# A change to a kernel

A Trainium2 kernel in raw Bass. Each change is traced through the code before it is run; then its result is given, and at the end why.

## The inputs

The reference program's inputs, by name, type and shape:

~~~text
x: float32 [6250, 256]
src: int32 [206250]
dst: int32 [206250]
L0_gnn_W: float32 [256, 256]
L0_gnn_att_src: float32 [4, 64]
L0_gnn_att_dst: float32 [4, 64]
L0_gnn_bias: float32 [256]
L0_ffn_ln_w: float32 [256]
L0_ffn_ln_b: float32 [256]
L0_ffn_W: float32 [256, 256]
L0_ffn_b: float32 [256]
~~~

## The kernel

This version passes the check below. Parts that the changes do not touch are left out, as marked.

~~~python
import concourse.bass as bass
from concourse import mybir
from contextlib import ExitStack
F32 = mybir.dt.float32
I32 = mybir.dt.int32
U32 = mybir.dt.uint32
ALU = mybir.AluOpType
ACT = mybir.ActivationFunctionType
AX = mybir.AxisListType
N, C, H, HID = 6250, 256, 4, 64
E_IN = 206250
P = 128
NT = -(-N // P)
NX = NT + NT % 2
TAIL = N - (NT - 1) * P
NODES = NX * P
ZROW = NT * P
ROW = C + H
T = 8
BE = P * T
NB = -(-E_IN // BE)
# ... lines 22 to 27 stand in the diff
assert E_IN % EL == 0
EC = E_IN // EL
NEG = -1.0e30
SLOPE = 0.2
EPS = 1e-5
ITERS = 30
CH = 2
NC = NX // CH
U = 5
assert NC % U == 0
HS = 100.0
class Chain:
    def __init__(self, eng, sem, done=0):
        self.eng, self.sem, self.base, self.n, self.reg = eng, sem, done, 0, 0
    def add(self, ins):
        self.n += 1
        return ins.then_inc(self.sem, 1)
    def wait(self):
        self.eng.wait_ge(self.sem, self.reg + (self.base + self.n))
def turns(eng, count, body, chain=None, written=1):
    for i in range(written):
        start = chain.n if chain else 0
        body(i)
    if chain:
        per = chain.n - start
        chain.base, chain.n = chain.base + chain.n, 0
    with eng.Fori(written, count) as i:
        if chain:
            chain.reg = (i - written) * per
        body(i)
    if chain:
        assert chain.n == per
        chain.base, chain.n, chain.reg = chain.base + per * (count - written), 0, 0
def wait_count(eng, sem, count):
    if isinstance(count, int) and count <= 0:
# ... lines 63 to 69 stand in the diff
    agg = nc.dram_tensor("agg", (NT * P, ROW), F32).ap()
    with ExitStack() as ctx:
# ... lines 72 to 78 stand in the diff
            head_reset=sb("head_reset", [P, T]),
            half_neg=sb("half_neg", [P, NX]),
            bst=sb("bst", [P, NX, 6]),
            mv=sb("mv", [P, NX, 2]),
            ve=sb("ve", [P, NX]),
            rstd=sb("rstd", [P, NX]),
            nmr=sb("nmr", [P, NX]),
# ... lines 86 to 92 stand in the diff
        )
# ... lines 94 to 126 stand in the diff
        fWs = sb("fWs", [P, 2, C])
        fWr = sb("fWr", [P, 2, C])
        lnwb = sb("lnwb", [P, C])
        lnbb = sb("lnbb", [P, C])
        fbc = sb("fbc", [P, 2])
# ... lines 132 to 140 left out
        ps_b = pb("ps_b")
        ps_mk = pb("ps_mk")
        s_in = sem("s_in")
        s_pads = sem("s_pads")
        s_iota = sem("s_iota")
# ... lines 146 to 152 stand in the diff
        s_rstd = sem("s_rstd")
        s_xn = sem("s_xn")
        s_xt = sem("s_xt")
        s_xtc = sem("s_xtc")
# ... lines 157 to 164 left out
        with nc.Block() as block:
            @block.sync
            def _(sp):
                sp.wait_ge(s_pads, 1)
                sp.dma_start(X[:, 0:NT - 1, :], x[0:(NT - 1) * P, :].rearrange("(t p) c -> p t c", p=P)).then_inc(s_in, 16)
                sp.dma_start(X[0:TAIL, NT - 1, :], x[(NT - 1) * P:N, :]).then_inc(s_in, 16)
# ... lines 171 to 181 stand in the diff
                        sp.nop(nofuse=True)
                        sp.dma_start(haug[bass.ds((i * TURN + u) * P, P), :], hrow[:, u, 0:ROW]).then_inc(s_hst[u], 16)
                        sp.dma_start(anode[bass.ds((i * TURN + u) * P, P), :], hrow[:, u, ROW:ROW + H]).then_inc(s_hst[u], 16)
# ... lines 185 to 191 stand in the diff
                act.dma_start(fWs[:, :, :], fW.rearrange("(k p) n -> p k n", p=P)).then_inc(s_in, 16)
                act.dma_start(attb[:, 0, :], att_src.rearrange("h f -> (h f)").partition_broadcast(P)).then_inc(s_in, 16)
                act.dma_start(attb[:, 1, :], att_dst.rearrange("h f -> (h f)").partition_broadcast(P)).then_inc(s_in, 16)
                act.dma_start(lnwb[:, :], ln_w.partition_broadcast(P)).then_inc(s_in, 16)
                act.dma_start(lnbb[:, :], ln_b.partition_broadcast(P)).then_inc(s_in, 16)
# ... lines 197 to 205 stand in the diff
                        wait_count(act, s_xt, i * TURN + (u + 1) - TURN)
                        act.nop(nofuse=True)
                        nc.scalar.activation(xn[:, u, :], X[:, bass.ds(i * TURN + u, 1), :], ACT.Identity,
                                             scale=rstd[:, bass.ds(i * TURN + u, 1)],
                                             bias=nmr[:, bass.ds(i * TURN + u, 1)]).then_inc(s_xn, 1)
                turns(act, NX // TURN, normalise)
            @block.gpsimd
            def _(pool):
                ch = Chain(pool, s_pprep)
                nc.gpsimd.memset(X[:, NT - 1:NX, :], 0.0)
                nc.gpsimd.memset(padsrc[:, :], 0)
# ... lines 217 to 219 left out
                nc.gpsimd.iota(iota_i[:, :], pattern=[[1, STEPS]], base=0, channel_multiplier=0)
# ... lines 221 to 223 left out
                ch.add(nc.gpsimd.memset(half_neg[:, :], -0.5))
                ch.wait()
                pool.wait_ge(s_stats, 1)
                ch.add(nc.gpsimd.tensor_tensor(rstd[:, :], ve[:, :], half_neg[:, :], ALU.pow))
                ch.wait()
                ch.add(nc.gpsimd.tensor_tensor(nmr[:, :], rstd[:, :], mv[:, :, 0], ALU.mult))
                ch.wait()
                nc.gpsimd.tensor_scalar(nmr[:, :], nmr[:, :], -1.0, None, ALU.mult).then_inc(s_rstd, 1)
            @block.vector
            def _(dve):
# ... lines 234 to 236 left out
                v.tensor_copy(iota_k[:, :], iota_i[:, :])
                v.memset(head_reset[:, :], 0.0)
                v.memset(key[:, :], 1.0e9)
                ch.add(v.tensor_copy(part[:, :], part_i[:, :]))
                ch.wait()
# ... lines 242 to 248 stand in the diff
                ch.add(last)
                ch.wait()
                for t in range(NX):
                    last = v.bn_aggr(mv[:, t, :], bst[:, t, :])
# ... lines 253 to 264 stand in the diff
                for k in range(2):
                    for a in range(2):
                        last = v.tensor_tensor(wprod[:, k, a, :], W[:, k, 0:C], attb[:, a, :], ALU.mult)
                ch.add(last)
                ch.wait()
                for k in range(2):
                    for a in range(2):
                        last = v.tensor_reduce(W[:, k, C + a * H:C + (a + 1) * H],
                                               wprod[:, k, a, :].rearrange("p (h f) -> p h f", h=H),
                                               axis=AX.X, op=ALU.add)
                last.then_inc(s_wf, 1)
                dve.wait_ge(s_wf, 1)
                for k in range(2):
                    v.tensor_tensor(fWr[:, k, :], fWs[:, k, :], lnwb[:, :], ALU.mult)
                    last = v.tensor_tensor(wprod[:, k, 0, :], fWs[:, k, :], lnbb[:, :], ALU.mult)
                ch.add(last)
                ch.wait()
                v.tensor_reduce(rowmean[:, :], fWr[:, :, :], axis=AX.X, op=ALU.add)
                ch.add(v.tensor_reduce(bcol[:, :], wprod[:, :, 0, :], axis=AX.X, op=ALU.add))
                ch.wait()
                v.tensor_scalar(rowmean[:, :], rowmean[:, :], 1.0 / C, None, ALU.mult)
                ch.add(v.tensor_tensor(bcol[:, :], bcol[:, :], fbc[:, :], ALU.add))
                ch.wait()
                for k in range(2):
                    v.tensor_scalar(fWr[:, k, :], fWr[:, k, :], rowmean[:, k:k + 1], None, ALU.subtract)
                    last = v.tensor_scalar(bdiag[:, k, :], ident[:, :], bcol[:, k:k + 1], HS, ALU.mult, ALU.mult)
                last.then_inc(s_wf, 1)
                dve.wait_ge(s_mk, 1)
                ch.add(v.tensor_copy(m_k[:, :], ps_mk[:, 0:STEPS]))
                ch.wait()
                ch.add(v.tensor_tensor(d_k[:, :], iota_k[:, :], m_k[:, :], ALU.subtract))
                ch.wait()
                v.tensor_scalar(base_k[:, :], d_k[:, :], float(P), None, ALU.mult)
                v.memset(first_k[:, 0:1], 1.0)
                ch.add(v.tensor_tensor(first_k[:, 1:], d_k[:, 1:], d_k[:, 0:STEPS - 1], ALU.subtract))
# ... lines 300 to 305 stand in the diff
                ch.wait()
                ch.add(v.tensor_scalar(tab_f[:, 2, :], tab_f[:, 2, :], float(ZROW), 0.0, ALU.add, ALU.max))
# ... lines 308 to 314 stand in the diff
                v.tensor_copy(b100[:, :], ps_b[:, 0:C])
                def copy_rows(i):
                    for u in range(TURN):
                        dve.wait_ge(s_xt, i * TURN + (u + 1))
# ... lines 319 to 321 left out
                        wait_count(dve, s_hst[u], i * 32)
                        v.tensor_copy(hrow[:, u, :], ps_h[u][:, 0:C + 2 * H]).then_inc(s_hrow, 1)
                turns(dve, NX // TURN, copy_rows)
            @block.tensor
# ... lines 326 to 331 stand in the diff
                pe.wait_ge(s_wf, 2)
                for a in range(2):
                    for k in range(2):
                        nc.tensor.transpose(ps_wt[a][:, k * P:(k + 1) * P], fWr[:, k, a * P:(a + 1) * P], ident[:, :])
                for k in range(2):
                    last = mm(ps_b[:, k * P:(k + 1) * P], ones[:, :], bdiag[:, k, :], start=True, stop=True)
                last.then_inc(s_wt, 1)
                def project(i):
                    for u in range(TURN):
                        pe.wait_ge(s_xn, i * TURN + (u + 1))
                        for k in range(2):
                            last = nc.tensor.transpose(ps_xt[u][:, k * P:(k + 1) * P], xn[:, u, k * P:(k + 1) * P], ident[:, :])
                        last.then_inc(s_xt, 1)
                    for u in range(TURN):
                        pe.wait_ge(s_xtc, i * TURN + (u + 1))
                        wait_count(pe, s_hrow, i * TURN + (u + 1) - TURN)
                        for k in range(2):
                            last = mm(ps_h[u][:, 0:C + 2 * H], xT[:, u, k, :], W[:, k, :], start=(k == 0), stop=(k == 1))
                        last.then_inc(s_h, 1)
                turns(pe, NX // TURN, project)
# ... lines 352 to 366 stand in the diff
        tr = sb("tr", [P, R, 2 * H])
        rel = sb("rel", [P, R, T])
        fadd = sb("fadd", [P, R, H * T])
        onehot_b = sb("onehot_b", [P, R, T, P], BF16)
        onehot = sb("onehot", [P, R, T, P])
        onehotT = sb("onehotT", [P, R, T, P])
        ident_b = sb("ident_b", [P, P], BF16)
        sv = sb("sv", [P, R, H * T])
# ... lines 375 to 386 left out
        scaled = sb("scaled", [P, R, ROW])
        ez = sb("ez", [P, R, T, H])
        lz = sb("lz", [P, R, T, H])
        el = sb("el", [P, R, T, H])
        TH = T // 2
        ps_ot = [pb(f"ps_ot{i}", TH * P, BF16) for i in range(2)]
        ps_tr = pb("ps_tr")
        ps_in = pb("ps_in")
        ps_mn = pb("ps_mn")
        ps_ex = pb("ps_ex")
# ... lines 397 to 405 stand in the diff
        s_onehotf = sem("s_onehotf")
        s_ot = sem("s_ot")
        s_otc = sem("s_otc")
        s_tr = sem("s_tr")
# ... lines 410 to 420 left out
        s_w = sem("s_w")
        s_msg = sem("s_msg")
        s_sum = sem("s_sum")
        s_acc = sem("s_acc")
        s_datt = sem("s_datt")
        TURNS = STEPS // R
        def back(i, u, lag):
            if u >= lag:
                return i, u - lag
            return (i - 1, u - lag + R) if not (isinstance(i, int) and i == 0) else None
        def schedule(stages):
            def body(i):
                for u in range(R):
                    for stage, lag in stages:
                        at = back(i, u, lag)
                        if at:
                            stage(*at)
            return body
        def drain(stages, first=0):
            for extra in range(max(lag for _, lag in stages)):
                for stage, lag in stages:
                    if lag > extra:
                        k = STEPS + extra - lag
                        stage(k // R, k % R)
        with nc.Block() as block:
            @block.sync
            def _(sp):
                def load(i, u):
                    k = i * R + u
                    wait_count(sp, s_acc, k + 1 - R)
                    sp.nop(nofuse=True)
# ... lines 452 to 458 stand in the diff
                    sp.dma_start(selfr[:, u, :], haug[bass.ds(zb, P), :]).then_inc(s_ld[u], 16)
                    sp.dma_start(an[:, u, :], anode[bass.ds(nb, P), :]).then_inc(s_ld[u], 16)
                def store(i, u):
                    k = i * R + u
                    sp.wait_ge(s_acc, k + 1)
                    sp.nop(nofuse=True)
# ... lines 465 to 468 left out
                    sp.nop(nofuse=True)
                    nb = sp.value_load(tab_i[0:1, 1, bass.ds(k, 1)], min_val=0, max_val=(NT - 1) * P)
                    sp.dma_start(agg[bass.ds(nb, P), :], acc[:, u, :]).then_inc(s_st[u], 16)
                stages = [(load, 0), (store, LAG)]
                turns(sp, TURNS, schedule(stages), written=2)
                drain(stages)
                for u in range(R):
# ... lines 476 to 490 stand in the diff
                    act.wait_ge(s_trT, i * R + (u + 1))
                    nc.scalar.activation(ffT[:, :], ps_tr[0:H, P:2 * P], ACT.Copy).then_inc(s_ffT, 1)
                def onehots(i, u):
                    k = i * R + u
                    act.wait_ge(s_onehot, k + 1)
                    nc.scalar.activation(onehot[:, u, :, :], onehot_b[:, u, :, :], ACT.Copy).then_inc(s_onehotf, 1)
                    act.wait_ge(s_ot, k + 1)
                    for b in range(2):
                        last = nc.scalar.activation(onehotT[:, u, b * TH:(b + 1) * TH, :],
                                                    ps_ot[b][:, :].rearrange("p (t e) -> p t e", e=P), ACT.Copy)
                    last.then_inc(s_otc, 1)
                def rescale(i, u):
                    act.wait_ge(s_dal, i * R + (u + 1))
# ... lines 504 to 510 stand in the diff
            @block.vector
            def _(dve):
                ch = Chain(dve, s_datt)
                v = nc.vector
                v.memset(run[:, :], NEG)
                v.memset(mx[:, R - 1, :, :], 0.0)
                v.tensor_copy(ident_b[:, :], ident[:, :]).then_inc(s_identb, 1)
                ch.add(v.memset(acc[:, R - 1, :], 0.0))
                ch.wait()
                def one_hots(i, u):
                    k = i * R + u
                    dve.wait_ge(s_ld[u], (i + 1) * (16 * LOADS))
                    ch.add(v.tensor_scalar(rel[:, u, :], dw[:, u, 1:T + 1], base_k[:, bass.ds(k, 1)], None, ALU.subtract))
                    v.tensor_tensor(neq[:, u, :], dw[:, u, 1:T + 2], dw[:, u, 0:T + 1], ALU.not_equal)
                    ch.add(v.tensor_scalar(ff[:, u, :], dw[:, u, 1:T + 1], dw[:, u, 0:1], NEG, ALU.not_equal, ALU.mult))
                    v.tensor_scalar(tr[:, u, H:2 * H], dw[:, u, T:T + 1].to_broadcast([P, H]), dw[:, u, 0:1], NEG,
                                    ALU.not_equal, ALU.mult)
                    ch.wait()
                    v.tensor_tensor(onehot_b[:, u, :, :], rel[:, u, :].unsqueeze(2).to_broadcast([P, T, P]),
                                    iota_k[:, 0:P].unsqueeze(1).to_broadcast([P, T, P]),
                                    ALU.is_equal).then_inc(s_onehot, 1)
                    v.scalar_tensor_tensor(out=fadd[:, u, :].rearrange("p (h t) -> p h t", h=H),
                                           in0=neq[:, u, 0:T].unsqueeze(1).to_broadcast([P, H, T]),
                                           scalar=NEG, in1=head_reset[:, :].unsqueeze(1).to_broadcast([P, H, T]),
# ... lines 535 to 543 stand in the diff
                    v.tensor_copy(tr[:, u, 0:H], seg[:, u, :].rearrange("p (h t) -> p h t", h=H)[:, :, T - 1]).then_inc(s_tr, 1)
                def over_partitions(i, u):
                    dve.wait_ge(s_ffT, i * R + (u + 1))
                    v.tensor_tensor_scan(run[:, 1:P + 1], ffT[:, :], ps_tr[0:H, 0:P], NEG,
                                         ALU.add, ALU.max).then_inc(s_run, 1)
                def segment_ends(i, u):
                    dve.wait_ge(s_enter, i * R + (u + 1))
                    ch.add(v.tensor_tensor(ent[:, u, :, :], ff[:, u, :].unsqueeze(1).to_broadcast([P, H, T]),
                                           ps_in[:, 0:H].unsqueeze(2).to_broadcast([P, H, T]), ALU.add))
# ... lines 553 to 556 left out
                    v.tensor_tensor(lastmax[:, u, :, 0:H], full[:, u, :, :].rearrange("p h t -> p t h"),
                                    lastmax[:, u, :, H].unsqueeze(2).to_broadcast([P, T, H]),
                                    ALU.mult).then_inc(s_lastmax, 1)
                def node_max(i, u):
# ... lines 561 to 563 left out
                    ch.add(v.tensor_scalar(absent[:, u:u + 1], ps_mn[:, H:H + 1], -1.0, -NEG, ALU.add, ALU.mult))
                    ch.add(v.scalar_tensor_tensor(out=mx[:, u, 0, :], in0=mx[:, prev, 1, :], scalar=keep_k[:, bass.ds(k, 1)],
                                                  in1=selfr[:, u, C:ROW], op0=ALU.mult, op1=ALU.add))
# ... lines 567 to 571 left out
                    ch.add(v.tensor_tensor(zz[:, u, :, :], mx[:, u, :, :],
                                           an[:, u, :].unsqueeze(1).to_broadcast([P, 2, H]), ALU.add))
                    ch.wait()
                    v.scalar_tensor_tensor(out=nodev[:, u, 0:2, :], in0=zz[:, u, :, :], scalar=SLOPE, in1=zz[:, u, :, :],
                                           op0=ALU.mult, op1=ALU.max).then_inc(s_nodev, 1)
                    dve.wait_ge(s_nodev, k + 1)
                    v.tensor_tensor(dal[:, u, :], nodev[:, u, 0, :], nodev[:, u, 1, :], ALU.subtract).then_inc(s_dal, 1)
# ... lines 579 to 585 stand in the diff
                    ch.wait()
                    ch.add(v.tensor_tensor(ez[:, u, :, :], lz[:, u, :, :], exv[:, :, 0, :], ALU.subtract))
                    ch.wait()
# ... lines 589 to 598 stand in the diff
                    prev = (u - 1) % R
                    keep, first = keep_k[:, bass.ds(k, 1)], first_k[:, bass.ds(k, 1)]
                    wait_count(dve, s_acc, k)
                    v.scalar_tensor_tensor(out=scaled[:, u, 0:C], in0=acc[:, prev, 0:C], scalar=keep,
                                           in1=selfr[:, u, 0:C], op0=ALU.mult, op1=ALU.add)
                    ch.add(v.tensor_scalar(scaled[:, u, C:ROW], acc[:, prev, C:ROW], keep, first, ALU.mult, ALU.add))
                    dve.wait_ge(s_alpha, k + 1)
                    dve.nop(nofuse=True)
                    ch.wait()
                    v.tensor_tensor(scaled[:, u, 0:C].rearrange("p (h f) -> p h f", h=H),
                                    scaled[:, u, 0:C].rearrange("p (h f) -> p h f", h=H),
                                    alpha[:, u, :].unsqueeze(2).to_broadcast([P, H, HID]), ALU.mult)
                    ch.add(v.tensor_tensor(scaled[:, u, C:ROW], scaled[:, u, C:ROW], alpha[:, u, :], ALU.mult))
                def running_sums(i, u):
                    k = i * R + u
                    dve.wait_ge(s_sum, k + 1)
                    wait_count(dve, s_st[u], i * 16)
                    dve.nop(nofuse=True)
                    ch.wait()
                    v.tensor_tensor(acc[:, u, :], scaled[:, u, :], ps_sum[u % SB][:, 0:ROW], ALU.add).then_inc(s_acc, 1)
                stages = [(segment_max, 1), (segment_ends, 2), (running_sums, 4), (messages(0), 3),
                          (over_partitions, 1), (one_hots, 0), (node_max, 2), (messages(1), 3), (rescaled, 3), (logits, 2)]
                turns(dve, TURNS, schedule(stages), ch, written=2)
                drain(stages)
            @block.tensor
            def _(pe):
                mm, xp = nc.tensor.matmul, nc.tensor.transpose
                def transposed_onehots(i, u):
# ... lines 627 to 629 left out
                    for t in range(T):
                        last = xp(ps_ot[t // TH][:, (t % TH) * P:(t % TH + 1) * P], onehot_b[:, u, t, :], ident_b[:, :])
                    last.then_inc(s_ot, 1)
                def last_values(i, u):
# ... lines 634 to 636 left out
                    xp(ps_tr[0:H, 0:P], tr[:, u, 0:H], ident[:, :])
                    xp(ps_tr[0:H, P:2 * P], tr[:, u, H:2 * H], ident[:, :]).then_inc(s_trT, 1)
                def entering(i, u):
# ... lines 640 to 642 left out
                    mm(ps_in[:, 0:H], run[:, 0:P], ident[0:H, 0:H], start=True, stop=True).then_inc(s_enter, 1)
                def block_max(i, u):
# ... lines 645 to 648 left out
                    for t in range(T):
                        last = mm(ps_mn[:, 0:H + 1], onehot[:, u, t, :], lastmax[:, u, t, :], start=(t == 0), stop=(t == T - 1))
                    last.then_inc(s_mn, 1)
                def at_edges(i, u):
# ... lines 653 to 656 left out
                    for t in range(T):
                        last = mm(ps_ex[:, t * 2 * H:(t + 1) * 2 * H], onehotT[:, u, t, :],
                                  nodev[:, u, 1:3, :].rearrange("p j h -> p (j h)"), start=True, stop=True)
                    last.then_inc(s_ex, 1)
                def sums(b):
                    def half(i, u):
                        k = i * R + u
                        if b == 0:
# ... lines 665 to 671 stand in the diff
                    return half
                pe.wait_ge(s_identb, 1)
                stages = [(last_values, 1), (block_max, 2), (sums(0), 3), (entering, 1), (transposed_onehots, 0),
# ... lines 675 to 688 stand in the diff
        th = sb("th", [P, U, CH * C])
        h1 = sb("h1", [P, U, CH * C])
        h2 = sb("h2", [P, U, CH * C])
        h2T = sb("h2T", [P, U, CH * C])
# ... lines 693 to 707 left out
        s_silu = sem("s_silu")
        s_ve = sem("s_ve")
        s_r = sem("s_r")
        s_xp = sem("s_xp")
# ... lines 712 to 717 stand in the diff
        s_out = sem("s_out")
        TURNS = NC // U
        ALL = ITERS * NC
        def chunk_rows(ap, j):
            return ap[:, bass.ds(j * CH, CH), :].rearrange("p a c -> p (a c)")
        def iterate(eng, turn):
            turn(0, 0)
            turn(U, U)
            with eng.Fori(2, TURNS) as b:
                turn(b * U, b * U)
            with eng.Fori(1, ITERS) as it:
                with eng.Fori(0, TURNS) as b:
                    turn(it * NC + b * U, b * U)
# ... lines 731 to 736 stand in the diff
                sp.dma_start(den[:, :, :], agg[:, C:ROW].rearrange("(t p) h -> p t h", p=P)).then_inc(s_den, 16)
                sp.wait_ge(s_fin, 1)
                sp.dma_start(out[0:(NT - 1) * P, :].rearrange("(t p) c -> p t c", p=P), X[:, 0:NT - 1, :]).then_inc(s_out, 16)
                sp.dma_start(out[(NT - 1) * P:N, :], X[0:TAIL, NT - 1, :]).then_inc(s_out, 16)
                sp.wait_ge(s_out, 32)
# ... lines 742 to 747 stand in the diff
                nc.gpsimd.tensor_tensor(nmr[:, :], rstd[:, :], mv[:, :, 0], ALU.mult).then_inc(s_x1root, 1)
                def turn(q0, j0):
                    for u in range(U):
                        q = q0 + u
                        pool.wait_ge(s_tanh, q + 1)
                        wait_count(pool, s_silu, q + 1 - U)
                        pool.nop(nofuse=True)
                        nc.gpsimd.tensor_tensor(h1[:, u, :], chunk_rows(Hs, j0 + u), th[:, u, :], ALU.add).then_inc(s_add, 1)
                        if not (isinstance(q, int) and q < 3):
                            root(q - 3, (u - 3) % U)
                def root(q, u):
                    pool.wait_ge(s_ve, q + 1)
                    pool.wait_ge(s_aff, q + (NC + 1 - U))
                    nc.gpsimd.tensor_tensor(r100[:, u, :], cve[:, u, :], half_neg[:, 0:CH], ALU.pow).then_inc(s_r, 1)
# ... lines 762 to 765 left out
            def _(act):
# ... lines 767 to 775 left out
                def turn(q0, j0):
                    for u in range(U):
# ... lines 778 to 780 left out
                        act.nop(nofuse=True)
                        nc.scalar.activation(th[:, u, :], chunk_rows(Hs, j0 + u), ACT.Tanh, scale=1.0 / HS).then_inc(s_tanh, 1)
                        if not (isinstance(q, int) and q < 1):
                            silu(q - 1, (u - 1) % U)
                        if not (isinstance(q, int) and q < 3):
# ... lines 786 to 791 left out
            def _(dve):
                ch = Chain(dve, s_dffn)
                v = nc.vector
                v.memset(Hs[:, NT:NX, :], 0.0)
                dve.wait_ge(s_den, 16)
# ... lines 797 to 802 stand in the diff
                    ch.add(v.tensor_tensor(hs, hs, rd.to_broadcast([P, QT * H, HID]), ALU.mult))
                ch.wait()
                for b in range(NT // QT):
                    hs = Hs[:, b * QT:(b + 1) * QT, :]
                    ch.add(v.tensor_tensor(hs, hs, gbb[:, :].unsqueeze(1).to_broadcast([P, QT, C]), ALU.add))
                ch.wait()
                for b in range(NT // QT):
                    xs = X[:, b * QT:(b + 1) * QT, :].rearrange("p t c -> p (t c)")
# ... lines 811 to 813 left out
                for t in range(NX):
                    last = v.bn_stats(bst[:, t, :], X[:, t, :])
                ch.add(last)
                ch.wait()
                for t in range(NX):
                    last = v.bn_aggr(mv[:, t, :], bst[:, t, :])
                ch.add(last)
                ch.wait()
                v.tensor_scalar(ve[:, :], mv[:, :, 1], EPS, None, ALU.add).then_inc(s_x1var, 1)
                dve.wait_ge(s_x1root, 1)
                v.tensor_scalar(nmr[:, :], nmr[:, :], -HS, None, ALU.mult)
                ch.add(v.tensor_scalar(rstd[:, :], rstd[:, :], HS, None, ALU.mult))
                ch.wait()
                for j in range(NC):
                    for a in range(CH):
                        t = j * CH + a
                        last = v.tensor_scalar(Hs[:, t, :], X[:, t, :], rstd[:, t:t + 1], nmr[:, t:t + 1], ALU.mult, ALU.add)
                    last.then_inc(s_aff, 1)
                def stats(q, u):
# ... lines 833 to 837 left out
                    dve.nop(nofuse=True)
# ... lines 839 to 843 left out
                    v.tensor_scalar(cve[:, u, :], cmv[:, u, :, 1], EPS, 1.0 / (HS * HS), ALU.add, ALU.mult).then_inc(s_ve, 1)
                def affine(q, j, u):
                    dve.wait_ge(s_prod, q + 1)
                    dve.wait_ge(s_r, q + 1)
                    for a in range(CH):
                        last = v.scalar_tensor_tensor(out=Hs[:, bass.ds(j * CH + a, 1), :].rearrange("p a c -> p (a c)"),
                                                      in0=ps_g[u][:, a * C:(a + 1) * C],
                                                      scalar=r100[:, u, a:a + 1], in1=b100[:, :], op0=ALU.mult, op1=ALU.add)
# ... lines 852 to 861 left out
                with dve.Fori(1, TURNS) as b:
                    turn(b * U, b * U)
                with dve.Fori(1, ITERS - 1) as it:
                    with dve.Fori(0, TURNS) as b:
                        turn(it * NC + b * U, b * U)
                with dve.Fori(0, TURNS - 1) as b:
# ... lines 868 to 870 left out
                for b in range(NT // QT):
                    xs = X[:, b * QT:(b + 1) * QT, :].rearrange("p t c -> p (t c)")
                    hs = Hs[:, b * QT:(b + 1) * QT, :].rearrange("p t c -> p (t c)")
                    last = v.scalar_tensor_tensor(out=xs, in0=hs, scalar=1.0 / HS, in1=xs, op0=ALU.mult, op1=ALU.add)
                last.then_inc(s_fin, 1)
            @block.tensor
            def _(pe):
                def transposes(q, u):
                    pe.wait_ge(s_silu, q + 1)
                    wait_count(pe, s_h2T, q + 1 - XD[u])
                    for n in range(CH * 2):
                        last = nc.tensor.transpose(ps_x[XB[u]][:, n * P:(n + 1) * P], h2[:, u, n * P:(n + 1) * P], ident[:, :])
# ... lines 883 to 891 left out
                def turn(q0, j0):
                    for u in range(U):
                        q = q0 + u
                        transposes(q, u)
                        if not (isinstance(q, int) and q < 2):
# ... lines 897 to 900 left out
def kernel(x, src, dst, L0_gnn_W, L0_gnn_att_src, L0_gnn_att_dst, L0_gnn_bias,
# ... lines 902 to 905 left out
    arrays = {
        "x": x, "src": src, "dst": dst, "gnn_W": L0_gnn_W, "att_src": L0_gnn_att_src,
# ... lines 908 to 913 left out
    args = [nc.dram_tensor(n, a.shape, mybir.dt.from_np(a.dtype), kind="ExternalInput").ap() for n, a in arrays.items()]
    out = nc.dram_tensor("out", (N, C), F32, kind="ExternalOutput").ap()
    build(nc, *args, out)
    return run_bass_kernel_spmd(nc, [arrays], core_ids=[0]).results[0]["out"]
~~~

## The check

Each version is built for the chip and then run in the instruction-level simulator with its race detector on. The run must end, and the outputs must be finite and agree with the reference within bounds. A version can fail by a data race, a semaphore race, a deadlock, NaN or inf, wrong values, a read of memory that it has not written, or a refusal by the build. The simulator fills memory that was never written with NaN and refuses most reads of bytes that still belong to an earlier tile.

## Change 1, to the kernel above

~~~diff
--- before.py
+++ after.py
@@ -22,6 +22,8 @@
 EPAD = NB * BE
 STEPS = NB - 1 + NT
 R = 5
+RG = 8
+GB = -(-NB // RG) * RG
 assert STEPS % R == 0
 LAG = R
 EL = 125
@@ -63,7 +65,7 @@
         return
     eng.wait_ge(sem, count)
 def build(nc, x, src, dst, gW, att_src, att_dst, gbias, ln_w, ln_b, fW, fb, out):
-    srcp = nc.dram_tensor("srcp", (EPAD,), U32).ap()
+    srcp = nc.dram_tensor("srcp", (GB * BE,), U32).ap()
     dstp = nc.dram_tensor("dstp", (EPAD + 8,), F32).ap()
     haug = nc.dram_tensor("haug", (NODES, ROW), F32).ap()
     anode = nc.dram_tensor("anode", (NODES, H), F32).ap()
@@ -72,7 +74,6 @@
         sb = lambda name, shape, dt=F32: ctx.enter_context(nc.sbuf_tensor(name, shape, dt))
         sem = lambda name: ctx.enter_context(nc.semaphore(name))
         res = dict(
-            X=sb("X", [P, NX, C]),
             ident=sb("ident", [P, P]),
             iota_k=sb("iota_k", [P, STEPS]),
             is_last_lane=sb("is_last_lane", [P, T]),
@@ -86,7 +87,9 @@
             base_k=sb("base_k", [P, STEPS]),
             first_k=sb("first_k", [P, STEPS]),
             keep_k=sb("keep_k", [P, STEPS]),
-            tab_i=sb("tab_i", [1, 3, STEPS], I32),
+            tab_i=sb("tab_i", [1, 5, STEPS], I32),
+            free_i=sb("free_i", [1, NB - 1], I32),
+            idx_all=sb("idx_all", [P, GB, T], U32),
             WT=sb("WT", [P, 2, C]),
             b100=sb("b100", [P, C]),
             gbb=sb("gbb", [P, C]),
@@ -94,33 +97,39 @@
         done = prepare(nc, sem, res, x, src, dst, gW, att_src, att_dst, gbias, ln_w, ln_b, fW, fb,
                        srcp, dstp, haug, anode)
         attend(nc, sem, res, srcp, dstp, haug, anode, agg)
-        scan_ffn(nc, sem, res, agg, out)
+        scan_ffn(nc, sem, res, x, agg, out)
 def prepare(nc, sem, res, x, src, dst, gW, att_src, att_dst, gbias, ln_w, ln_b, fW, fb,
             srcp, dstp, haug, anode):
-    X, ident, iota_k, mv, rstd, nmr, ve = (res[n] for n in ("X", "ident", "iota_k", "mv", "rstd", "nmr", "ve"))
+    ident, iota_k, mv, rstd, nmr, ve = (res[n] for n in ("ident", "iota_k", "mv", "rstd", "nmr", "ve"))
     bst, half_neg, is_last_lane, head_reset = (res[n] for n in ("bst", "half_neg", "is_last_lane", "head_reset"))
     base_k, first_k, keep_k, tab_i = (res[n] for n in ("base_k", "first_k", "keep_k", "tab_i"))
     WT, b100, gbb = res["WT"], res["b100"], res["gbb"]
+    free_i, idx_all = res["free_i"], res["idx_all"]
     MB = NB - 1 - P
     with ExitStack() as ctx:
         sb = lambda name, shape, dt=F32: ctx.enter_context(nc.sbuf_tensor(name, shape, dt))
         pb = lambda name: ctx.enter_context(nc.psum_tensor(name, [P, 512], F32))
+        X = sb("X", [P, NX, C])
         ones = sb("ones", [P, P])
         iota_i = sb("iota_i", [P, STEPS], I32)
         part_i = sb("part_i", [P, 1], I32)
         part = sb("part", [P, 1])
         lane_i = sb("lane_i", [P, T], I32)
-        key_i = sb("key_i", [P, 2], I32)
-        key_t = sb("key_t", [P, 2], I32)
+        end_i = sb("end_i", [1, NB - 1], I32)
+        end_t = sb("end_t", [1, NB - 1], I32)
+        end_f = sb("end_f", [1, NB - 1])
+        zero_f = sb("zero_f", [1, NB - 1])
+        end_m = sb("end_m", [1, NB - 1])
+        keyrow = sb("keyrow", [1, NB - 1])
         key = sb("key", [P, 2])
         keycmp = sb("keycmp", [P, 2, STEPS])
         m_k = sb("m_k", [P, STEPS])
         d_k = sb("d_k", [P, STEPS])
-        tab_f = sb("tab_f", [1, 3, STEPS])
+        tab_f = sb("tab_f", [1, 4, STEPS])
         dst_i = sb("dst_i", [P, EC], I32)
         dst_f = sb("dst_f", [P, EC])
         padrow = sb("padrow", [1, EPAD + 8 - E_IN])
-        padsrc = sb("padsrc", [1, EPAD - E_IN], U32)
+        padsrc = sb("padsrc", [1, GB * BE - E_IN], U32)
         W = sb("W", [P, 2, C + 2 * H])
         attb = sb("attb", [P, 2, C])
         wprod = sb("wprod", [P, 2, 2, C])
@@ -146,7 +155,10 @@
         s_ones = sem("s_ones")
         s_dstf = sem("s_dstf")
         s_edges = sem("s_edges")
+        s_keyrow = sem("s_keyrow")
+        s_keycol = sem("s_keycol")
         s_keycmp = sem("s_keycmp")
+        s_idx = sem("s_idx")
         s_mk = sem("s_mk")
         s_tab = sem("s_tab")
         s_stats = sem("s_stats")
@@ -171,11 +183,13 @@
                 sp.dma_start(dst_i[0:EL, :], dst.rearrange("(p c) -> p c", c=EC)).then_inc(s_in, 16)
                 sp.dma_start(srcp[0:E_IN].rearrange("(p c) -> p c", c=EC),
                              src.rearrange("(p c) -> p c", c=EC)).then_inc(s_edges, 16)
-                sp.dma_start(srcp[E_IN:EPAD].rearrange("(a n) -> a n", a=1), padsrc[:, :]).then_inc(s_edges, 16)
+                sp.dma_start(srcp[E_IN:GB * BE].rearrange("(a n) -> a n", a=1), padsrc[:, :]).then_inc(s_edges, 16)
                 sp.dma_start(dstp[0:1].rearrange("(a n) -> a n", a=1), padrow[:, 0:1]).then_inc(s_edges, 16)
                 sp.dma_start(dstp[E_IN + 1:EPAD + 8].rearrange("(a n) -> a n", a=1), padrow[:, 1:]).then_inc(s_edges, 16)
                 sp.wait_ge(s_dstf, 1)
                 sp.dma_start(dstp[1:E_IN + 1].rearrange("(p c) -> p c", c=EC), dst_f[0:EL, :]).then_inc(s_edges, 16)
+                sp.wait_ge(s_edges, 16 * 5)
+                sp.dma_start(idx_all[:, :, :], srcp.rearrange("(b p t) -> p b t", p=P, t=T)).then_inc(s_idx, 16)
                 def store_rows(i):
                     for u in range(TURN):
                         sp.wait_ge(s_hrow, i * TURN + (u + 1))
@@ -185,7 +199,7 @@
                 turns(sp, NX // TURN, store_rows)
                 for u in range(TURN):
                     sp.wait_ge(s_hst[u], 32 * (NX // TURN))
-                sp.wait_ge(s_edges, 16 * 5)
+                sp.wait_ge(s_idx, 16)
             @block.scalar
             def _(act):
                 act.dma_start(W[:, :, 0:C], gW.rearrange("(k p) n -> p k n", p=P)).then_inc(s_in, 16)
@@ -197,9 +211,8 @@
                 act.dma_start(gbb[:, :], gbias.partition_broadcast(P)).then_inc(s_in, 16)
                 with nc.allow_non_contiguous_dma(reason="single elements: a bias as a column, block ends"):
                     act.dma_start(fbc[:, :], fb.rearrange("(k p) -> p k", p=P)).then_inc(s_in, 16)
-                    ends = dst[0:(NB - 1) * BE].rearrange("(m e) -> m e", e=BE)
-                    act.dma_start(key_i[:, 0:1], ends[0:P, BE - 1:BE]).then_inc(s_in, 16)
-                    act.dma_start(key_i[0:MB, 1:2], ends[P:NB - 1, BE - 1:BE]).then_inc(s_in, 16)
+                    ends = dst[0:(NB - 1) * BE].rearrange("(m e) -> e m", e=BE)
+                    act.dma_start(end_i[:, :], ends[BE - 1:BE, :]).then_inc(s_in, 16)
                 act.wait_ge(s_rstd, 1)
                 def normalise(i):
                     for u in range(TURN):
@@ -242,7 +255,7 @@
                 v.memset(head_reset[:, 0:1], NEG)
                 v.tensor_scalar(ident[:, :], iota_k[:, 0:P], part[:, :], None, ALU.is_equal)
                 v.tensor_scalar(is_last_lane[:, :], lane_i[:, :], float(BE - 1), None, ALU.is_equal)
-                dve.wait_ge(s_in, 16 * 13)
+                dve.wait_ge(s_in, 16 * 12)
                 v.tensor_copy(dst_f[0:EL, :], dst_i[0:EL, :]).then_inc(s_dstf, 1)
                 for t in range(NX):
                     last = v.bn_stats(bst[:, t, :], X[:, t, :])
@@ -253,12 +266,21 @@
                 ch.add(last)
                 ch.wait()
                 v.tensor_scalar(ve[:, :], mv[:, :, 1], EPS, None, ALU.add).then_inc(s_stats, 1)
-                v.tensor_scalar(key_t[:, 0:1], key_i[:, 0:1], 7, None, ALU.arith_shift_right)
-                ch.add(v.tensor_scalar(key_t[0:MB, 1:2], key_i[0:MB, 1:2], 7, None, ALU.arith_shift_right))
-                ch.wait()
-                v.tensor_tensor(key[:, 0:1], key_t[:, 0:1], part[:, :], ALU.add)
-                ch.add(v.scalar_tensor_tensor(out=key[0:MB, 1:2], in0=key_t[0:MB, 1:2], scalar=float(P),
-                                              in1=part[0:MB, :], op0=ALU.add, op1=ALU.add))
+                v.memset(zero_f[:, :], 0.0)
+                ch.add(v.tensor_scalar(end_t[:, :], end_i[:, :], 7, None, ALU.arith_shift_right))
+                ch.wait()
+                ch.add(v.tensor_copy(end_f[:, :], end_t[:, :]))
+                ch.wait()
+                ch.add(v.tensor_tensor_scan(end_m[:, :], zero_f[:, :], end_f[:, :], 0.0, ALU.add, ALU.max))
+                ch.wait()
+                v.tensor_tensor(keyrow[:, :], end_m[:, :], iota_k[0:1, 0:NB - 1], ALU.add).then_inc(s_keyrow, 1)
+                dve.wait_ge(s_keyrow, 1)
+                ch.add(v.tensor_scalar(end_f[:, :], keyrow[:, :], 1.0, 2.0, ALU.add, ALU.mult))
+                ch.wait()
+                v.tensor_copy(free_i[:, :], end_f[:, :])
+                dve.wait_ge(s_keycol, 1)
+                v.tensor_copy(key[:, 0:1], ps_b[:, 0:1])
+                ch.add(v.tensor_copy(key[0:MB, 1:2], ps_b[0:MB, 1:2]))
                 ch.wait()
                 v.tensor_scalar(keycmp[:, 0, :], iota_k[:, :], key[:, 0:1], None, ALU.is_gt)
                 v.tensor_scalar(keycmp[:, 1, :], iota_k[:, :], key[:, 1:2], None, ALU.is_gt).then_inc(s_keycmp, 1)
@@ -300,6 +322,8 @@
                 ch.wait()
                 v.tensor_scalar(keep_k[:, :], first_k[:, :], -1.0, 1.0, ALU.mult, ALU.add)
                 v.tensor_scalar(tab_f[:, 0, :], m_k[0:1, :], float(BE), None, ALU.mult)
+                v.tensor_scalar(tab_f[:, 3, :], m_k[0:1, :], 1.0, None, ALU.add)
+                v.tensor_copy(tab_i[:, 4, :], m_k[0:1, :])
                 v.tensor_scalar(tab_f[:, 1, :], base_k[0:1, :], 0.0, float((NT - 1) * P), ALU.max, ALU.min)
                 ch.add(v.scalar_tensor_tensor(out=tab_f[:, 2, :], in0=base_k[0:1, :], scalar=-float(ZROW),
                                               in1=first_k[0:1, :], op0=ALU.add, op1=ALU.mult))
@@ -308,7 +332,8 @@
                 ch.wait()
                 ch.add(v.tensor_scalar(tab_f[:, 2, :], tab_f[:, 2, :], float(ZROW), None, ALU.min))
                 ch.wait()
-                v.tensor_copy(tab_i[:, :, :], tab_f[:, :, :]).then_inc(s_tab, 1)
+                v.tensor_copy(tab_i[:, 0:4, :], tab_f[:, :, :])
+                v.tensor_scalar(tab_i[:, 4, :], tab_i[:, 4, :], RG - 1, None, ALU.bitwise_and).then_inc(s_tab, 1)
                 dve.wait_ge(s_wt, 1)
                 for a in range(2):
                     v.tensor_copy(WT[:, a, :], ps_wt[a][:, 0:C])
@@ -326,6 +351,9 @@
             def _(pe):
                 mm = nc.tensor.matmul
                 pe.wait_ge(s_ones, 1)
+                pe.wait_ge(s_keyrow, 1)
+                mm(ps_b[:, 0:1], keyrow[:, 0:P], ident[0:1, 0:1], start=True, stop=True)
+                mm(ps_b[0:MB, 1:2], keyrow[:, P:NB - 1], ident[0:1, 0:1], start=True, stop=True).then_inc(s_keycol, 1)
                 pe.wait_ge(s_keycmp, 1)
                 mm(ps_mk[:, 0:STEPS], ones[:, :], keycmp[:, 0, :], start=True, stop=False)
                 mm(ps_mk[:, 0:STEPS], ones[:, :], keycmp[:, 1, :], start=False, stop=True).then_inc(s_mk, 1)
@@ -352,15 +380,19 @@
 def attend(nc, sem, res, srcp, dstp, haug, anode, agg):
     ident, iota_k, is_last_lane, head_reset = (res[n] for n in ("ident", "iota_k", "is_last_lane", "head_reset"))
     base_k, first_k, keep_k, tab_i = (res[n] for n in ("base_k", "first_k", "keep_k", "tab_i"))
+    free_i, idx_all = res["free_i"], res["idx_all"]
     BF16 = mybir.dt.bfloat16
     with ExitStack() as ctx:
         sb = lambda name, shape, dt=F32: ctx.enter_context(nc.sbuf_tensor(name, shape, dt))
         pb = lambda name, w=512, dt=F32: ctx.enter_context(nc.psum_tensor(name, [P, w], dt))
-        idx = sb("idx", [P, R, T], U32)
+        idx = sb("idx", [P, 2, T], U32)
+        G = sb("G", [P, RG, T, ROW])
+        SM = 3
+        SMD = [2, 2, 5, 3, 3]
+        M = sb("M", [P, SM, T, ROW])
         dw = sb("dw", [P, R, T + 2])
         selfr = sb("selfr", [P, R, ROW])
         an = sb("an", [P, R, H])
-        G = sb("G", [P, R, T, ROW])
         acc = sb("acc", [P, R, ROW])
         neq = sb("neq", [P, R, T + 1])
         ff = sb("ff", [P, R, T])
@@ -397,9 +429,11 @@
         SB = 2
         ps_sum = [pb(f"ps_sum{i}") for i in range(SB)]
         SD = [(u - max(v for v in range(u - R, u) if (v % R) % SB == u % SB)) for u in range(R)]
-        LOADS = 5
+        LOADS = 4
         s_ld = [sem(f"s_ld{u}") for u in range(R)]
-        s_g = [sem(f"s_g{u}") for u in range(R)]
+        s_g = [sem(f"s_g{u}") for u in range(RG)]
+        s_idxc = sem("s_idxc")
+        s_block = sem("s_block")
         s_st = [sem(f"s_st{u}") for u in range(R)]
         s_identb = sem("s_identb")
         s_onehot = sem("s_onehot")
@@ -452,7 +486,6 @@
                     eb = sp.value_load(tab_i[0:1, 0, bass.ds(k, 1)], min_val=0, max_val=EPAD - BE)
                     nb = sp.value_load(tab_i[0:1, 1, bass.ds(k, 1)], min_val=0, max_val=(NT - 1) * P)
                     zb = sp.value_load(tab_i[0:1, 2, bass.ds(k, 1)], min_val=0, max_val=ZROW)
-                    sp.dma_start(idx[:, u, :], srcp[bass.ds(eb, BE)].rearrange("(p t) -> p t", t=T)).then_inc(s_ld[u], 16)
                     sp.dma_start(dw[:, u, 0:T], dstp[bass.ds(eb, BE)].rearrange("(p t) -> p t", t=T)).then_inc(s_ld[u], 16)
                     sp.dma_start(dw[:, u, T:T + 2],
                                  dstp[bass.ds(eb + T, BE)].rearrange("(p t) -> p t", t=T)[:, 0:2]).then_inc(s_ld[u], 16)
@@ -476,15 +509,39 @@
                     sp.wait_ge(s_st[u], TURNS * 16)
             @block.gpsimd
             def _(pool):
-                def gather(i, u):
-                    pool.wait_ge(s_ld[u], (i + 1) * (16 * LOADS))
+                def place(b, u):
+                    nc.gpsimd.tensor_copy(idx[:, u % 2, :].unsqueeze(1), idx_all[:, bass.ds(b, 1), :]).then_inc(s_idxc, 1)
+                def arrived(i, u):
+                    pool.wait_ge(s_g[u], (i + 1) * (16 * T))
                     pool.nop(nofuse=True)
-                    for t in range(T):
-                        pool.indirect_dma_start(
-                            out=G[:, u, t, :], out_offset=None, in_=haug[:, :],
-                            in_offset=bass.IndirectOffsetOnAxis(ap=idx[:, u, t:t + 1], axis=0),
-                        ).then_inc(s_g[u], 16)
-                turns(pool, TURNS, schedule([(gather, 0)]))
+                    pool.sem_inc(s_block, 1)
+                def gather(i):
+                    later = not (isinstance(i, int) and i == 0)
+                    for u in range(RG):
+                        b = i * RG + u
+                        if later:
+                            done = pool.value_load(free_i[0:1, bass.ds(b - RG, 1)], min_val=2, max_val=2 * STEPS)
+                            pool.wait_ge(s_msg, done)
+                            pool.nop(nofuse=True)
+                        pool.wait_ge(s_idxc, b + 1)
+                        pool.nop(nofuse=True)
+                        for t in range(T):
+                            pool.indirect_dma_start(
+                                out=G[:, u, t, :], out_offset=None, in_=haug[:, :],
+                                in_offset=bass.IndirectOffsetOnAxis(ap=idx[:, u % 2, t:t + 1], axis=0),
+                            ).then_inc(s_g[u], 16)
+                            if t == 2 and u:
+                                arrived(i, u - 1)
+                            elif t == 2 and later:
+                                arrived(i - 1, RG - 1)
+                            if t == 3 and not (isinstance(b, int) and b == GB - 1):
+                                place(b + 1, u + 1)
+                place(0, 0)
+                gather(0)
+                with pool.Fori(1, GB // RG - 1) as i:
+                    gather(i)
+                gather(GB // RG - 1)
+                arrived(GB // RG - 1, RG - 1)
             @block.scalar
             def _(act):
                 def flags(i, u):
@@ -504,7 +561,8 @@
                     nc.scalar.activation(alpha[:, u, :], dal[:, u, :], ACT.Exp).then_inc(s_alpha, 1)
                 def weights(i, u):
                     act.wait_ge(s_el, i * R + (u + 1))
-                    nc.scalar.activation(G[:, u, :, C:ROW], el[:, u, :, :], ACT.Exp).then_inc(s_w, 1)
+                    wait_count(act, s_sum, i * R + (u + 1 - SMD[u]))
+                    nc.scalar.activation(M[:, u % SM, :, C:ROW], el[:, u, :, :], ACT.Exp).then_inc(s_w, 1)
                 stages = [(flags, 1), (onehots, 0), (rescale, 2), (weights, 2)]
                 turns(act, TURNS, schedule(stages), written=2)
                 drain(stages)
@@ -535,9 +593,13 @@
                                            op0=ALU.mult, op1=ALU.add)
                     ch.add(v.tensor_tensor(lastmax[:, u, :, H], neq[:, u, 1:T + 1], is_last_lane[:, :], ALU.max))
                 def segment_max(i, u):
-                    dve.wait_ge(s_g[u], (i + 1) * (16 * T))
+                    k = i * R + u
+                    begun = dve.value_load(tab_i[0:1, 3, bass.ds(k, 1)], min_val=1, max_val=NB)
+                    slot = dve.value_load(tab_i[0:1, 4, bass.ds(k, 1)], min_val=0, max_val=RG - 1)
+                    dve.wait_ge(s_block, begun)
+                    dve.nop(nofuse=True)
                     ch.add(v.tensor_copy(sv[:, u, :].rearrange("p (h t) -> p h t", h=H),
-                                         G[:, u, :, C:ROW].rearrange("p t h -> p h t")))
+                                         G[:, bass.ds(slot, 1), :, C:ROW].rearrange("p a t h -> p (a h) t")))
                     ch.wait()
                     ch.add(v.tensor_tensor_scan(seg[:, u, :], fadd[:, u, :], sv[:, u, :], NEG, ALU.add, ALU.max))
                     ch.wait()
@@ -579,7 +641,8 @@
                 def logits(i, u):
                     dve.wait_ge(s_ex, i * R + (u + 1))
                     exv = ps_ex[:, 0:T * 2 * H].rearrange("p (t j h) -> p t j h", t=T, j=2)
-                    ch.add(v.tensor_tensor(ez[:, u, :, :], G[:, u, :, C:ROW], exv[:, :, 1, :], ALU.add))
+                    ch.add(v.tensor_tensor(ez[:, u, :, :], sv[:, u, :].rearrange("p (h t) -> p t h", h=H),
+                                           exv[:, :, 1, :], ALU.add))
                     ch.wait()
                     ch.add(v.scalar_tensor_tensor(out=lz[:, u, :, :], in0=ez[:, u, :, :], scalar=SLOPE, in1=ez[:, u, :, :],
                                                   op0=ALU.mult, op1=ALU.max))
@@ -589,10 +652,15 @@
                     v.tensor_scalar(el[:, u, :, :], ez[:, u, :, :], 0.0, None, ALU.min).then_inc(s_el, 1)
                 def messages(b):
                     def half(i, u):
-                        dve.wait_ge(s_w, i * R + (u + 1))
-                        gh = G[:, u, b * TH:(b + 1) * TH, 0:C].rearrange("p t (h f) -> p t h f", h=H)
-                        v.tensor_tensor(gh, gh, G[:, u, b * TH:(b + 1) * TH, C:ROW].unsqueeze(3)
-                                        .to_broadcast([P, TH, H, HID]), ALU.mult).then_inc(s_msg, 1)
+                        k = i * R + u
+                        slot = dve.value_load(tab_i[0:1, 4, bass.ds(k, 1)], min_val=0, max_val=RG - 1)
+                        dve.wait_ge(s_w, k + 1)
+                        dve.nop(nofuse=True)
+                        gh = G[:, bass.ds(slot, 1), b * TH:(b + 1) * TH, 0:C].rearrange("p a t (h f) -> p (a t) h f", h=H)
+                        mh = M[:, u % SM, b * TH:(b + 1) * TH, :]
+                        v.tensor_tensor(mh[:, :, 0:C].rearrange("p t (h f) -> p t h f", h=H), gh,
+                                        mh[:, :, C:ROW].unsqueeze(3).to_broadcast([P, TH, H, HID]),
+                                        ALU.mult).then_inc(s_msg, 1)
                     return half
                 def rescaled(i, u):
                     k = i * R + u
@@ -665,7 +733,7 @@
                             wait_count(pe, s_acc, k + 1 - SD[u])
                         pe.wait_ge(s_msg, 2 * k + (b + 1))
                         for t in range(b * TH, (b + 1) * TH):
-                            last = mm(ps_sum[u % SB][:, 0:ROW], onehot[:, u, t, :], G[:, u, t, :],
+                            last = mm(ps_sum[u % SB][:, 0:ROW], onehot[:, u, t, :], M[:, u % SM, t, :],
                                       start=(t == 0), stop=(t == T - 1))
                         if b:
                             last.then_inc(s_sum, 1)
@@ -675,14 +743,15 @@
                           (at_edges, 2), (sums(1), 3)]
                 turns(pe, TURNS, schedule(stages), written=2)
                 drain(stages)
-def scan_ffn(nc, sem, res, agg, out):
-    X, ident, mv, rstd, nmr, ve, bst, half_neg = (res[n] for n in ("X", "ident", "mv", "rstd", "nmr", "ve", "bst", "half_neg"))
+def scan_ffn(nc, sem, res, x, agg, out):
+    ident, mv, rstd, nmr, ve, bst, half_neg = (res[n] for n in ("ident", "mv", "rstd", "nmr", "ve", "bst", "half_neg"))
     WT, b100, gbb = res["WT"], res["b100"], res["gbb"]
     QT = 7
     assert NT % QT == 0
     with ExitStack() as ctx:
         sb = lambda name, shape, dt=F32: ctx.enter_context(nc.sbuf_tensor(name, shape, dt))
         pb = lambda name: ctx.enter_context(nc.psum_tensor(name, [P, 512], F32))
+        X = sb("X1", [P, NX, C])
         Hs = sb("Hs", [P, NX, C])
         den = sb("den", [P, NT, H])
         rden = sb("rden", [P, NT, H])
@@ -712,6 +781,8 @@
         s_h2T = sem("s_h2T")
         s_prod = sem("s_prod")
         s_dffn = sem("s_dffn")
+        s_x1in = sem("s_x1in")
+        s_x1pad = sem("s_x1pad")
         s_bn = sem("s_bn")
         s_pffn = sem("s_pffn")
         s_fin = sem("s_fin")
@@ -731,6 +802,9 @@
         with nc.Block() as block:
             @block.sync
             def _(sp):
+                sp.dma_start(X[:, 0:NT - 1, :], x[0:(NT - 1) * P, :].rearrange("(t p) c -> p t c", p=P)).then_inc(s_x1in, 16)
+                sp.wait_ge(s_x1pad, 1)
+                sp.dma_start(X[0:TAIL, NT - 1, :], x[(NT - 1) * P:N, :]).then_inc(s_x1in, 16)
                 for b in range(NT // QT):
                     rows = agg[b * QT * P:(b + 1) * QT * P, :]
                     sp.dma_start(Hs[:, b * QT:(b + 1) * QT, :], rows[:, 0:C].rearrange("(t p) c -> p t c", p=P)).then_inc(s_agg, 16)
@@ -742,6 +816,7 @@
             @block.gpsimd
             def _(pool):
                 ch = Chain(pool, s_pffn)
+                nc.gpsimd.memset(X[:, NT - 1:NX, :], 0.0).then_inc(s_x1pad, 1)
                 pool.wait_ge(s_x1var, 1)
                 ch.add(nc.gpsimd.tensor_tensor(rstd[:, :], ve[:, :], half_neg[:, :], ALU.pow))
                 ch.wait()
@@ -797,6 +872,7 @@
                 ch.add(v.reciprocal(rden[:, :, :], den[:, :, :]))
                 ch.wait()
                 dve.wait_ge(s_agg, 16 * (NT // QT))
+                dve.wait_ge(s_x1in, 32)
                 for b in range(NT // QT):
                     hs = Hs[:, b * QT:(b + 1) * QT, :].rearrange("p t (h f) -> p (t h) f", h=H)
                     rd = rden[:, b * QT:(b + 1) * QT, :].rearrange("p t h -> p (t h)").unsqueeze(2)
~~~

### Trace

1. Hunks in order.
 - Constants: `RG = 8`, `GB`. `srcp` grows to `GB * BE`.
 - `res`: `X` leaves; `tab_i` gets 5 rows; `free_i` and `idx_all` are added.
 - prepare tiles: local `X`, `end_*`, `zero_f`, `keyrow`, a 4-row `tab_f`, a longer `padsrc`; semaphores `s_keyrow`, `s_keycol`, `s_idx`.
 - prepare SP: longer pad store, `idx_all` load. ACT: one `end_i` load replaces two. DVE: `s_in` 13 to 12, a key row by scan, key columns from `ps_b`, two new table rows. PE: two K=1 matmuls into `ps_b`.
 - attend: `G` has 8 block slots, `M` 3 slots, `idx` 2; `LOADS` 4; `s_idxc`, `s_block`; pool loop rewritten; `weights`, `segment_max`, `logits`, `messages` and `sums` moved to `M`, `sv` or dynamic slots.
 - scan_ffn: `X1` reloaded from `x`, with `s_x1in` and `s_x1pad`.

2. Sizes. NT=49, NX=50, NB=202, STEPS=250, GB=208, MB=73. `padsrc` has 212992-206250=6742 words, matching `srcp[E_IN:GB * BE]`. The `memset(padsrc[:, :], 0)` covers the new length, so blocks 202 to 207 and the tail of 201 hold index 0.

3. Does `s_in` 12 match? SP posts X, X tail and dst_i (3). ACT posts W, fWs, attb twice, lnwb, lnbb, gbb, fbc and ends (9). That makes 12 DMAs, all of them awaited in full.

4. `idx_all` load. SP waits `s_edges` 80: src, padsrc, two padrow pieces and dst_f are five. It is thus ordered after every write of `srcp`. It makes 128*208/16=1664 descriptors per engine, far below the limit of 65,535. SP ends on `s_idx` 16. Nothing DVE needs for `s_dstf` depends on this wait, so no cycle appears.

5. Key row. `ends[BE - 1:BE, :]` is [1,201], into `end_i` [1,201]. Shift, copy and scan are each separated by `ch.wait()`; `zero_f` is set ahead of the counted shift. The scan computes max(0+state, end_f), a running maximum. `keyrow` = end tile + m, with `iota_k[0:1, 0:201]` inside 250 columns. `free_i` = 2*(key+1); DVE waits `s_keyrow` before reading the row back. The largest key is 48+200=248, giving 498, below `max_val` 500.

6. Matmuls: lhsT [1,128] with `ident[0:1, 0:1]` gives [128,1]; the second gives [73,1]. Does the second `start=True` damage column 0? The Trainium skill says the flag clears written bits, not data, and nothing accumulates here. MATMULs complete in order, so one `s_keycol` covers both. `ident` precedes `keyrow` on DVE. The later `ps_b` matmuls wait `s_wf` 2, which DVE raises after its two reads. Rows 73 and up of `key` column 1 keep 1.0e9.

7. Tables. m_k counts keys below k, so step k uses block m_k, and block m is last used at step key_m. Row 3 is m_k+1 (1 to 202). Row 4 is an integer copy, then `bitwise_and` 7 after intervening `ch.wait()` calls; the bitwise mode takes an integer immediate. `tab_i[:, 0:4, :]` matches the four rows of `tab_f`.

8. Pool, first trips. `place(0, 0)` raises `s_idxc` to 1. Block 0 waits 1, issues t=0..3, then `place(1, 1)` writes idx slot 1. Block 1: at t=2 `arrived(0, 0)` waits `s_g[0]` 128 and raises `s_block`; at t=3 `place(2, 2)` overwrites idx slot 0. Can a gather of block 0 still read slot 0? No: all eight have completed by that wait. Middle, i=1, u=0: b=8 loads `free_i[0]`; at t=2 `arrived(0, 7)` waits `s_g[7]` 128, before slot 7 is gathered again. u=7 calls `place(b+1, 8)`, slot 0, which the next u=0 reads. Last: i=25, b=207, `free_i[199]` is in range of 201, place is skipped, and the final `arrived` makes `s_block` 208.

9. Is `G` overwritten too early? Gather b waits `s_msg` at 2*(key_{b-8}+1), which is both halves of that block's last step. `segment_max` of that step ran two lags earlier on DVE. `logits` now reads `sv`, and nothing writes `G` except the gathers. The reuse is ordered.

10. Deadlock question: block b is announced only inside gather b+1, which first waits for block b-7's last step. DVE first needs block b at step K=key_{b-1}+1, at least key_{b-7}+7. When it stands in `segment_max(K)`, messages through K-3 have been issued. So that `s_msg` value arrives, and the cycle does not close.

11. `M` slots for u=0..4 are 0,1,2,0,1. Distances to the previous user are 2, 2, 5, 3, 3, equal to `SMD`. `weights` waits `s_sum` k+1-SMD, that is, the previous user's sums complete. Messages write after `s_w`, so they inherit the order. PE reads after `s_msg`, which follows `s_w`, so both the C and H columns are written. Could ACT stall? Before `weights(s-2)`, `onehots(s)` has waited `s_ot` of step s, and PE issues `sums(s-4)` before that. No cycle.

12. Loads: dw twice, selfr and an are four, matching `LOADS`. `sv` slot u is rewritten five steps later, after `logits` at lag 2; its [P,T,H] view agrees with `exv[:, :, 1, :]`.

13. Operand shapes: `"p a t (h f) -> p (a t) h f"` and `"p a t h -> p (a h) t"` fold a one-element axis, leaving at most three free dims. Whether the builder folds a size-1 axis whose stride does not chain is not printed; the Trainium skill does not say. It remains a small risk.

14. scan_ffn: the memset of `X[:, NT - 1:NX]` precedes the tail DMA through `s_x1pad`; the bulk load touches tiles 0 to 47 only. DVE waits `s_x1in` 32, the full total, before its first printed use of X, and so also inherits the memset. The attend DMAs (`s_st`, `s_g`, `s_ld`) are all awaited, so reusing their bytes is safe.

15. Space in attend: G 66560, M 24960, one-hots 51200, acc/selfr/scaled 15600, small tiles under about 10 KiB, res about 23500. That is about 190 KB, against roughly 208 KiB usable; not close.

16. Weighing: every new wait count matches its increments and no wait cycle closes. The riskiest new access is the gather into a reused `G` slot, closed by `pool.wait_ge(s_msg, done)` with `free_i`. The forecast is that the version passes, with a slight doubt about the dynamic-slice views.

Verdict before the run: it passes the check (chance of passing: 86 in 100).

### Result

The version passed the check.

## Why change 1 passed

A near version failed with a data race:

~~~text
RaceCondition: Single-core race (core 0)
WRITE(idx) without proper synchronization with prior op READ(idx) that updates s_g7 to 3088, but this WRITE only waited on s_g7 >= 3072.
Prior Instruction I-2276 :  PL DMACopy out=[dt.float32@G_set+14560:[[16640, 128], [1, 260]]] in=[dt.float32@haug_set:[[260, 6400], [1, 260]], dt.uint32@idx_set+8:[[16, 128], [1, 1]], R[Pool_last_index_2274]] queue=qPoolDynamic mode=Copy oob_is_err=True cce_op=AluOpType.bypass single_packet=False ant_dge_precooked=False  update:S[s_g7]+=16
Current Instruction I-2324 :  PL TensorCopy out=[dt.uint32@idx_set+8:[[16, 128], [1, 8]]] in=[dt.uint32@idx_all_set+1608:[[1664, 128], [1, 8]]]  update:S[s_idxc]++1
~~~

From that version to this one:

~~~diff
--- before.py
+++ after.py
@@ -517,7 +517,8 @@
                     pool.sem_inc(s_block, 1)
                 def gather(i):
+                    later = not (isinstance(i, int) and i == 0)
                     for u in range(RG):
                         b = i * RG + u
-                        if not isinstance(i, int):
+                        if later:
                             done = pool.value_load(free_i[0:1, bass.ds(b - RG, 1)], min_val=2, max_val=2 * STEPS)
                             pool.wait_ge(s_msg, done)
@@ -532,5 +533,5 @@
                             if t == 2 and u:
                                 arrived(i, u - 1)
-                            elif t == 2 and not isinstance(i, int):
+                            elif t == 2 and later:
                                 arrived(i - 1, RG - 1)
                             if t == 3 and not (isinstance(b, int) and b == GB - 1):
~~~

The easiest place to break is the two-slot `idx` at a turn boundary. Block 199 (i=24, u=7) gathers with slot 1; in the next turn block 200 calls `place(b + 1, u + 1)`, which rewrites slot 1 for block 201. Just before it, `elif t == 2 and later:` runs `arrived(i - 1, RG - 1)`, which for i=25 waits `s_g[7]` at 25*128 = 3200, all eight gathers of block 199.

The near version tested `not isinstance(i, int)`. The final `gather(GB // RG - 1)` passes a Python int, 25, so it skipped that call, as if it were turn 0. Its last wait on `s_g[7]` was 24*128 = 3072, as the message says. The read I-2276 takes the semaphore to 3088, the first gather of block 199. The write I-2324 reads `idx_all_set+1608`, which is 201*8, and writes `idx_set+8`, slot 1.

The same test skipped the `free_i` wait on `s_msg` for the last eight blocks, so `G` slots could be refilled early; no message shows that. The deciding rule comes from the message, and the Trainium skill agrees: only the full DMA increment shows that a DMA has finished.

On a chip. No chip run of this version is shown, and a pass in the simulator leaves that open.

The trace in hindsight. The forecast was right. Step 8 decided it: it found the hazard of rewriting `idx` under a running gather and closed it with `arrived`. It did so for slot 0 in turn 0; at the boundary it tied `arrived(0, 7)` only to `G` slot 7, not to the `idx` slot 1 that `place` rewrites next, and in the last turn it did not test `later` at u=0. Step 9 correctly closes the `G` reuse. Step 13 rested on unknown builder behaviour, and the pass settles that doubt about the folded views. Step 11 relied partly on lines left out of the PE bodies, and step 15 on an estimate of small tiles.

To carry over. When a loop is peeled into a first call, a runtime loop and a last call, evaluate each type-based guard such as `isinstance(i, int)` for the last call too, and check that its slot-reuse waits still run there.
